# A change to a kernel

A Trainium2 kernel in Tile for eight cores. Each change is traced through the code before it is run; then its result is given, and at the end why.

## The reference

~~~python
import numpy as np
import jax
import jax.numpy as jnp
def _softmax(x, axis=-1):
    return jax.nn.softmax(x, axis=axis)
def _gelu(x):
    return jax.nn.gelu(x, approximate=True)
def _silu(x):
    return jax.nn.silu(x)
def _sigmoid(x):
    return jax.nn.sigmoid(x)
def _layernorm(x, axis=-1, eps=1e-05):
    m = jnp.mean(x, axis=axis, keepdims=True)
    v = jnp.var(x, axis=axis, keepdims=True)
    return (x - m) / jnp.sqrt(v + eps)
def _scatter_add(tgt, idx, src, axis=0):
    return tgt.at[idx].add(src)
def _segment_sum(src, seg, n):
    return jax.ops.segment_sum(src, seg, n)
kernel_name = 'mk_adj_ffn_d1_adj_r2_e3c1ee'
def setup_float32(seed: int=0):
    np.random.seed(seed)
    _w = jnp.asarray
    def _rec_inputs():
        import jax
        import jax.numpy as jnp
        _gk = jax.random.key(0)
        x = -0.0002928 + 1 * jax.random.normal(jax.random.fold_in(_gk, 1), (16, 512, 128), jnp.float32)
        _w = (1.0 + jnp.arange(512, dtype=jnp.float32)) ** (-0.5)
        _w = _w / _w.mean()
        _pij = jnp.clip(0.00390625 * _w[:, None] * _w[None, :], 0.0, 1.0)
        _a = jax.random.uniform(jax.random.fold_in(_gk, 2), (16, 512, 512)) < _pij
        _af = _a.astype(jnp.float32)
        _af = _af * jax.random.uniform(jax.random.fold_in(_gk, 3), (16, 512, 512), jnp.float32, 0.05, 0.999995)
        adj = _af
        return (x, adj)
    x, adj = _rec_inputs()
    def _L0_gnn_setup():
        import jax, jax.numpy as jnp
        import numpy as np
        B, N, D = (4, 2048, 128)
        DENSITY = 0.02
        key = jax.random.key(0)
        kx, ka1, ka2, kwt, kbt, kwh, kth = jax.random.split(key, 7)
        x = jax.random.normal(kx, (B, N, D), dtype=jnp.float32)
        mask = jax.random.uniform(ka1, (B, N, N)) < DENSITY
        vals = jax.random.uniform(ka2, (B, N, N), dtype=jnp.float32)
        adj = jnp.where(mask, vals, 0.0).astype(jnp.float32)
        s = 0.02
        W_t = s * jax.random.normal(kwt, (D, D), dtype=jnp.float32)
        b_t = s * jax.random.normal(kbt, (D,), dtype=jnp.float32)
        W_h = s * jax.random.normal(kwh, (D, D), dtype=jnp.float32)
        theta = s * jax.random.normal(kth, (D, D), dtype=jnp.float32)
        return {'x': x, 'adj': adj, 'W_t': W_t, 'b_t': b_t, 'W_h': W_h, 'theta': theta}
    _L0_gnn_all = _L0_gnn_setup()
    _L0_gnn_in = {k: v for k, v in _L0_gnn_all.items() if k in ('W_t', 'b_t', 'W_h', 'theta')}
    del _L0_gnn_all
    def _L0_ffn_setup():
        import jax, jax.numpy as jnp
        import numpy as np
        B, S, D, F, E, K = (8, 1024, 128, 512, 8, 2)
        key = jax.random.key(0)
        ks = jax.random.split(key, 10)
        s = 0.02
        return {'x': jax.random.normal(ks[0], (B, S, D), dtype=jnp.float32), 'Wr': jax.random.normal(ks[1], (D, E), dtype=jnp.float32) * s, 'W1s': jax.random.normal(ks[2], (D, F), dtype=jnp.float32) * s, 'b1s': jnp.zeros((F,), dtype=jnp.float32), 'W2s': jax.random.normal(ks[3], (F, D), dtype=jnp.float32) * s, 'b2s': jnp.zeros((D,), dtype=jnp.float32), 'W1p': jax.random.normal(ks[4], (E, D, F), dtype=jnp.float32) * s, 'b1p': jnp.zeros((E, F), dtype=jnp.float32), 'W2p': jax.random.normal(ks[5], (E, F, D), dtype=jnp.float32) * s, 'b2p': jnp.zeros((E, D), dtype=jnp.float32)}
    _L0_ffn_all = _L0_ffn_setup()
    _L0_ffn_in = {k: v for k, v in _L0_ffn_all.items() if k in ('Wr', 'W1s', 'b1s', 'W2s', 'b2s', 'W1p', 'b1p', 'W2p', 'b2p')}
    del _L0_ffn_all
    return {'x': x, 'adj': adj, 'L0_gnn_W_t': _L0_gnn_in['W_t'], 'L0_gnn_b_t': _L0_gnn_in['b_t'], 'L0_gnn_W_h': _L0_gnn_in['W_h'], 'L0_gnn_theta': _L0_gnn_in['theta'], 'L0_ffn_Wr': _L0_ffn_in['Wr'], 'L0_ffn_W1s': _L0_ffn_in['W1s'], 'L0_ffn_b1s': _L0_ffn_in['b1s'], 'L0_ffn_W2s': _L0_ffn_in['W2s'], 'L0_ffn_b2s': _L0_ffn_in['b2s'], 'L0_ffn_W1p': _L0_ffn_in['W1p'], 'L0_ffn_b1p': _L0_ffn_in['b1p'], 'L0_ffn_W2p': _L0_ffn_in['W2p'], 'L0_ffn_b2p': _L0_ffn_in['b2p']}
def reference_float32(x, adj, L0_gnn_W_t, L0_gnn_b_t, L0_gnn_W_h, L0_gnn_theta, L0_ffn_Wr, L0_ffn_W1s, L0_ffn_b1s, L0_ffn_W2s, L0_ffn_b2s, L0_ffn_W1p, L0_ffn_b1p, L0_ffn_W2p, L0_ffn_b2p):
    import jax
    import jax.numpy as jnp
    def _L0_gnn_ref(x, adj, W_t, b_t, W_h, theta):
        import jax, jax.numpy as jnp
        import numpy as np
        B, N, D = (4, 2048, 128)
        DENSITY = 0.02
        in_degrees = jnp.sum(adj, axis=-1)
        norm = jnp.power(in_degrees + 1e-06, -0.5)[..., None]
        f_hom = jnp.einsum('bnd,de->bne', x, theta) * norm
        f_hom = jnp.einsum('bnm,bmd->bnd', adj, f_hom) * norm
        f_het = jnp.einsum('bnd,de->bne', x, W_h)
        gate = jax.nn.sigmoid(jnp.einsum('bnd,de->bne', x, W_t) + b_t)
        out = gate * f_hom + (1.0 - gate) * f_het
        return jax.nn.elu(out)
    def _L0_ffn_ref(x, Wr, W1s, b1s, W2s, b2s, W1p, b1p, W2p, b2p):
        import jax, jax.numpy as jnp
        import numpy as np
        B, S, D, F, E, K = (8, 1024, 128, 512, 8, 2)
        gelu = lambda t: jax.nn.gelu(t, approximate=False)
        shared = gelu(x @ W1s + b1s) @ W2s + b2s
        rw = jax.nn.softmax(x @ Wr, axis=-1)
        topw, topi = jax.lax.top_k(rw, K)
        topw = topw / jnp.sum(topw, axis=-1, keepdims=True)
        mask = jnp.sum(jax.nn.one_hot(topi, E, dtype=topw.dtype) * topw[..., None], axis=-2)
        h = gelu(jnp.einsum('bsd,edf->bsef', x, W1p) + b1p)
        priv = jnp.einsum('bsef,efd->bsed', h, W2p) + b2p
        routed = jnp.einsum('bsed,bse->bsd', priv, mask)
        return shared + routed
    x = x + _L0_gnn_ref(_layernorm(x, axis=-1), adj, L0_gnn_W_t, L0_gnn_b_t, L0_gnn_W_h, L0_gnn_theta)
    x = x + _L0_ffn_ref(_layernorm(x, axis=-1), L0_ffn_Wr, L0_ffn_W1s, L0_ffn_b1s, L0_ffn_W2s, L0_ffn_b2s, L0_ffn_W1p, L0_ffn_b1p, L0_ffn_W2p, L0_ffn_b2p)
    return x
_drawn_inputs = setup_float32
def setup_float32(seed=0):
    import zlib
    import numpy as np
    out = dict(_drawn_inputs(seed))
    spreads = {'L0_ffn_b1s': (0.0, 0.8),
     'L0_ffn_b2s': (0.0, 0.8),
     'L0_ffn_b1p': (0.0, 0.8),
     'L0_ffn_b2p': (0.0, 2.0)}
    factors = {'L0_gnn_b_t': 5.716,
     'L0_gnn_W_h': 8.0,
     'L0_ffn_Wr': 8.0,
     'L0_ffn_W1s': 8.0,
     'L0_ffn_W2s': 8.0,
     'L0_ffn_W1p': 8.0,
     'L0_ffn_W2p': 8.0}
    for name, (base, spread) in spreads.items():
        noise = np.random.default_rng([zlib.crc32(name.encode()), seed]).standard_normal(out[name].shape)
        drawn = base * np.exp(spread * noise) if base else spread * noise
        out[name] = jnp.asarray(drawn.astype(out[name].dtype))
    for name, factor in factors.items():
        out[name] = (out[name] * factor).astype(out[name].dtype)
    return out
def setup_inputs():
    return {k: jnp.asarray(v).astype(jnp.bfloat16) for k, v in setup_float32(0).items()}
def reference(**inputs):
    out = reference_float32(**{k: v.astype(jnp.float32) for k, v in inputs.items()})
    return jax.tree.map(lambda v: v.astype(jnp.bfloat16), out)
~~~

## The kernel

This version passes the check below.

~~~python
from contextlib import ExitStack
import concourse.bass as bass
import concourse.tile as tile
from concourse import mybir
from concourse.masks import make_identity
F32 = mybir.dt.float32
BF = mybir.dt.bfloat16
ACTF = mybir.ActivationFunctionType
OP = mybir.AluOpType
PE = mybir.EngineType.PE
def input_shard_spec():
    ax = ("core_a", "core_b", "hbm")
    return {"x": (ax, None, None), "adj": (ax, None, None)}
def kernel(tc, ins, outs):
    nc = tc.nc
    out = outs[0]
    with ExitStack() as es:
        cst = es.enter_context(tc.tile_pool(name="cst", bufs=1))
        wrk = es.enter_context(tc.tile_pool(name="wrk", bufs=2))
        hp = es.enter_context(tc.tile_pool(name="hp", bufs=2))
        ps1 = es.enter_context(tc.psum_pool(name="ps1", bufs=4))
        ps2 = es.enter_context(tc.psum_pool(name="ps2", bufs=2))
        ones = cst.tile([128, 512], BF, name="ones")
        nc.vector.memset(ones[:], 1.0)
        ident = cst.tile([128, 128], BF, name="ident")
        make_identity(nc, ident[:])
        neghalf = cst.tile([128, 4], F32, name="neghalf")
        nc.vector.memset(neghalf[:], -0.5)
        x_sb = cst.tile([128, 8, 128], BF, name="x_sb")
        adj_sb = cst.tile([128, 8, 512], BF, name="adj_sb")
        wg = cst.tile([128, 3, 128], BF, name="wg")
        bt = cst.tile([1, 128], BF, name="bt")
        wr = cst.tile([128, 8], BF, name="wr")
        b1 = cst.tile([36, 128], BF, name="b1")
        b2 = cst.tile([9, 128], BF, name="b2")
        w1 = cst.tile([128, 9, 512], BF, name="w1")
        w2 = cst.tile([128, 9, 4, 128], BF, name="w2")
        def load_x(b, eng):
            eng.dma_start(out=x_sb[:, b * 4:b * 4 + 4, :], in_=ins["x"][b].rearrange("(p i) d -> p i d", i=4))
        def load_adj(b, eng):
            eng.dma_start(out=adj_sb[:, b * 4:b * 4 + 4, :], in_=ins["adj"][b].rearrange("(p i) m -> p i m", i=4))
        load_x(0, nc.scalar)
        load_adj(0, nc.sync)
        nc.scalar.dma_start(out=wg[:, 2, :], in_=ins["L0_gnn_theta"][:, :])
        load_x(1, nc.sync)
        nc.scalar.dma_start(out=wg[:, 0, :], in_=ins["L0_gnn_W_t"][:, :])
        load_adj(1, nc.sync)
        nc.scalar.dma_start(out=wg[:, 1, :], in_=ins["L0_gnn_W_h"][:, :])
        nc.sync.dma_start(out=bt[:], in_=ins["L0_gnn_b_t"][:].rearrange("(o d) -> o d", o=1))
        nc.sync.dma_start(out=wr[:], in_=ins["L0_ffn_Wr"][:, :])
        nc.sync.dma_start(out=b1[0:32, :], in_=ins["L0_ffn_b1p"][:, :].rearrange("e (t f) -> (e t) f", f=128))
        nc.sync.dma_start(out=b1[32:36, :], in_=ins["L0_ffn_b1s"][:].rearrange("(t f) -> t f", f=128))
        nc.sync.dma_start(out=w1[:, 0:2, :], in_=ins["L0_ffn_W1p"][0:2].rearrange("e d f -> d e f"))
        nc.sync.dma_start(out=w1[:, 8, :], in_=ins["L0_ffn_W1s"][:, :])
        nc.sync.dma_start(out=w2[:, 0:2, :, :].rearrange("p e t d -> p (e t) d"), in_=ins["L0_ffn_W2p"][0:2].rearrange("e (t p) d -> p (e t) d", p=128))
        nc.sync.dma_start(out=w2[:, 8, :, :], in_=ins["L0_ffn_W2s"][:, :].rearrange("(t p) d -> p t d", p=128))
        nc.sync.dma_start(out=b2[0:8, :], in_=ins["L0_ffn_b2p"][:, :])
        nc.sync.dma_start(out=b2[8:9, :], in_=ins["L0_ffn_b2s"][:].rearrange("(o d) -> o d", o=1))
        for lo, hi in ((2, 5), (5, 8)):
            nc.sync.dma_start(out=w1[:, lo:hi, :], in_=ins["L0_ffn_W1p"][lo:hi].rearrange("e d f -> d e f"))
            nc.sync.dma_start(out=w2[:, lo:hi, :, :].rearrange("p e t d -> p (e t) d"), in_=ins["L0_ffn_W2p"][lo:hi].rearrange("e (t p) d -> p (e t) d", p=128))
        adjT = cst.tile([128, 2, 4, 512], BF, name="adjT")
        xn = cst.tile([128, 8, 128], BF, name="xn")
        xnT = cst.tile([128, 8, 128], BF, name="xnT")
        xn2 = cst.tile([128, 8, 128], BF, name="xn2")
        xn2T = cst.tile([128, 8, 128], BF, name="xn2T")
        x1 = cst.tile([128, 8, 128], F32, name="x1")
        mask = cst.tile([128, 8, 9], F32, name="mask")
        nc.vector.memset(mask[:], 1.0)
        maskb = cst.tile([128, 8, 9], BF, name="maskb")
        maskT = cst.tile([9, 8, 128], BF, name="maskT")
        warm = ps2.tile([128, 512], F32, name="warm", tag="q")
        for _ in range(9):
            nc.tensor.matmul(warm[:], lhsT=ones[:, 0:128], rhs=ones[:], start=True, stop=True)
        def layernorm(src, dst, t0, nt):
            st = wrk.tile([128, nt, 6], F32, name="st")
            mv = wrk.tile([128, nt, 2], F32, name="mv")
            for i in range(nt):
                nc.vector.bn_stats(out=st[:, i, :], in_=src[:, t0 + i, :])
            for i in range(nt):
                nc.vector.bn_aggr(out=mv[:, i, :], in_=st[:, i, :])
            ve = wrk.tile([128, nt], F32, name="ve")
            nc.vector.tensor_scalar(out=ve[:], in0=mv[:, :, 1], scalar1=1e-5, scalar2=None, op0=OP.add)
            rs = wrk.tile([128, nt], F32, name="rs")
            nc.gpsimd.tensor_tensor(out=rs[:], in0=ve[:], in1=neghalf[:, 0:nt], op=OP.pow)
            for i in range(nt):
                nc.vector.tensor_scalar(out=dst[:, t0 + i, :], in0=src[:, t0 + i, :], scalar1=mv[:, i, 0:1], scalar2=rs[:, i:i + 1], op0=OP.subtract, op1=OP.mult)
        def transp(src, dst, t0, nt):
            pt = ps1.tile([128, nt, 128], BF, name="pt", tag="p")
            for i in range(nt):
                nc.tensor.transpose(pt[:, i, :], src[:, t0 + i, :], ident[:])
            nc.vector.tensor_copy(dst[:, t0:t0 + nt, :], pt[:])
        def gnn_front(b):
            t0 = b * 4
            layernorm(x_sb, xn, t0, 4)
            for mt in range(4):
                pa = ps1.tile([128, 4, 128], BF, name="pa", tag="p")
                for i in range(4):
                    nc.tensor.transpose(pa[:, i, :], adj_sb[:, t0 + i, mt::4], ident[:])
                if mt % 2 == 0:
                    nc.scalar.copy(adjT[:, b, mt, :], pa[:].rearrange("p i n -> p (i n)"))
                else:
                    nc.vector.tensor_copy(adjT[:, b, mt, :], pa[:].rearrange("p i n -> p (i n)"))
            transp(xn, xnT, t0, 4)
            pd = ps1.tile([128, 4], F32, name="pd", tag="p")
            for i in range(4):
                for mt in range(4):
                    nc.tensor.matmul(pd[:, i:i + 1], lhsT=adjT[:, b, mt, i * 128:(i + 1) * 128], rhs=ones[:, 0:1], start=(mt == 0), stop=(mt == 3))
            dg = wrk.tile([128, 4], F32, name="dg")
            nc.vector.tensor_scalar(out=dg[:], in0=pd[:], scalar1=1e-6, scalar2=None, op0=OP.add)
            nrm = wrk.tile([128, 4], F32, name="nrm")
            nc.gpsimd.tensor_tensor(out=nrm[:], in0=dg[:], in1=neghalf[:], op=OP.pow)
            hnrm = wrk.tile([128, 4], F32, name="hnrm")
            nc.gpsimd.tensor_scalar(out=hnrm[:], in0=nrm[:], scalar1=0.5, scalar2=0.0, op0=OP.mult, op1=OP.add)
            pz = ps1.tile([128, 4, 128], F32, name="pz", tag="p")
            for i in range(4):
                nc.tensor.matmul(pz[:, i, :], lhsT=xnT[:, t0 + i, :], rhs=wg[:, 2, :], start=True, stop=True)
            z = wrk.tile([128, 4, 128], BF, name="z")
            for i in range(4):
                if i % 2 == 0:
                    nc.vector.tensor_scalar(out=z[:, i, :], in0=pz[:, i, :], scalar1=nrm[:, i:i + 1], scalar2=None, op0=OP.mult)
                else:
                    nc.scalar.mul(z[:, i, :], pz[:, i, :], nrm[:, i:i + 1])
            pth = ps2.tile([128, 4, 256], F32, name="pth", tag="q")
            for i in range(4):
                nc.tensor.matmul(pth[:, i, :], lhsT=xnT[:, t0 + i, :], rhs=wg[:, 0:2, :].rearrange("p k d -> p (k d)"), start=True, stop=False)
                nc.tensor.matmul(pth[:, i, 0:128], lhsT=ones[0:1, 0:128], rhs=bt[:], start=False, stop=True)
            tg = wrk.tile([128, 4, 128], F32, name="tg")
            nc.scalar.activation(tg[:], pth[:, :, 0:128], ACTF.Tanh, scale=0.5)
            a2 = wrk.tile([128, 4, 128], F32, name="a2")
            nc.vector.scalar_tensor_tensor(out=a2[:], in0=tg[:], scalar=1.0, in1=pth[:, :, 128:256], op0=OP.subtract, op1=OP.mult)
            gn = wrk.tile([128, 4, 128], F32, name="gn")
            for i in range(4):
                nc.gpsimd.tensor_scalar(out=gn[:, i, :], in0=tg[:, i, :], scalar1=1.0, scalar2=hnrm[:, i:i + 1], op0=OP.add, op1=OP.mult)
            return z, a2, gn
        def gnn_back(b, z, a2, gn, g0, ng):
            t0 = b * 4 + g0
            ph = ps1.tile([128, ng, 128], F32, name="ph", tag="p")
            for i in range(ng):
                for mt in range(4):
                    n0 = (g0 + i) * 128
                    nc.tensor.matmul(ph[:, i, :], lhsT=adjT[:, b, mt, n0:n0 + 128], rhs=z[:, mt, :], start=(mt == 0), stop=(mt == 3))
            gh = wrk.tile([128, ng, 128], F32, name="gh")
            nc.vector.tensor_tensor(out=gh[:], in0=ph[:], in1=gn[:, g0:g0 + ng, :], op=OP.mult)
            o = wrk.tile([128, ng, 128], F32, name="o")
            nc.vector.scalar_tensor_tensor(out=o[:], in0=a2[:, g0:g0 + ng, :], scalar=-0.5, in1=gh[:], op0=OP.mult, op1=OP.add)
            rr = wrk.tile([128, ng, 128], F32, name="rr")
            nc.vector.tensor_scalar(out=rr[:], in0=o[:], scalar1=0.0, scalar2=None, op0=OP.min)
            ee = wrk.tile([128, ng, 128], F32, name="ee")
            nc.scalar.activation(ee[:], rr[:], ACTF.Exp)
            pp = wrk.tile([128, ng, 128], F32, name="pp")
            nc.vector.scalar_tensor_tensor(out=pp[:], in0=o[:], scalar=0.0, in1=x_sb[:, t0:t0 + ng, :], op0=OP.max, op1=OP.add)
            nc.vector.scalar_tensor_tensor(out=x1[:, t0:t0 + ng, :], in0=ee[:], scalar=-1.0, in1=pp[:], op0=OP.add, op1=OP.add)
            layernorm(x1, xn2, t0, ng)
            transp(xn2, xn2T, t0, ng)
        def route(b):
            t0 = b * 4
            pl = ps1.tile([128, 4, 8], F32, name="pl", tag="p")
            for i in range(4):
                nc.tensor.matmul(pl[:, i, :], lhsT=xn2T[:, t0 + i, :], rhs=wr[:], start=True, stop=True)
            top = wrk.tile([128, 4, 8], F32, name="top")
            lg = wrk.tile([128, 4, 8], F32, name="lg")
            nc.vector.tensor_copy(lg[:], pl[:])
            for i in range(4):
                nc.vector.max(out=top[:, i, :], in_=lg[:, i, :])
            sm = wrk.tile([128, 4, 1], F32, name="sm")
            nc.vector.tensor_tensor(out=sm[:], in0=top[:, :, 0:1], in1=top[:, :, 1:2], op=OP.add)
            sel = wrk.tile([128, 4, 8], F32, name="sel")
            nc.vector.tensor_tensor(out=sel[:], in0=lg[:], in1=top[:, :, 1:2].to_broadcast([128, 4, 8]), op=OP.is_ge)
            dl = wrk.tile([128, 4, 8], F32, name="dl")
            nc.vector.scalar_tensor_tensor(out=dl[:], in0=sm[:].to_broadcast([128, 4, 8]), scalar=-0.5, in1=lg[:], op0=OP.mult, op1=OP.add)
            td = wrk.tile([128, 4, 8], F32, name="td")
            nc.scalar.activation(td[:], dl[:], ACTF.Tanh)
            sl2 = wrk.tile([128, 4, 8], F32, name="sl2")
            nc.vector.tensor_scalar(out=sl2[:], in0=sel[:], scalar1=0.5, scalar2=None, op0=OP.mult)
            nc.vector.scalar_tensor_tensor(out=mask[:, t0:t0 + 4, 0:8], in0=td[:], scalar=1.0, in1=sl2[:], op0=OP.add, op1=OP.mult)
            nc.vector.tensor_copy(maskb[:, t0:t0 + 4, :], mask[:, t0:t0 + 4, :])
            pm = ps1.tile([9, 4, 128], BF, name="pm", tag="p")
            for i in range(4):
                nc.tensor.transpose(pm[:, i, :], maskb[:, t0 + i, :], ident[:])
            nc.vector.tensor_copy(maskT[:, t0:t0 + 4, :], pm[:])
        f0 = gnn_front(0)
        gnn_back(0, *f0, 0, 4)
        f1 = gnn_front(1)
        b1T = cst.tile([128, 36], F32, name="b1T")
        pb = ps1.tile([128, 36], BF, name="pb", tag="p")
        nc.tensor.transpose(pb[:], b1[:], ident[0:36, 0:36])
        nc.vector.tensor_copy(b1T[:], pb[:])
        route(0)
        gnn_back(1, *f1, 0, 4)
        route(1)
        acc = x1
        fin = cst.tile([128, 8, 128], BF, name="fin")
        every = [cst.tile([128, 8, 512], BF, name=f"every{b}") for b in range(2)]
        def mm1_steps(e, blocks, hh):
            steps = []
            if len(blocks) == 2:
                for ft in range(4):
                    def step(ft=ft):
                        phh = ps2.tile([128, 1024], F32, name="phh", tag="q")
                        for c in range(2):
                            nc.tensor.matmul(phh[:, c * 512:(c + 1) * 512], lhsT=w1[:, e, ft * 128:(ft + 1) * 128], rhs=xn2T[:, c * 4:c * 4 + 4, :].rearrange("p i n -> p (i n)"), start=True, stop=True)
                        nc.scalar.activation(hh[:, ft, :], phh[:], ACTF.Gelu, bias=b1T[:, e * 4 + ft:e * 4 + ft + 1])
                    steps.append(step)
            else:
                c = blocks[0]
                for fp in range(2):
                    def step(fp=fp):
                        phh = ps2.tile([128, 1024], F32, name="phh", tag="q")
                        for k in range(2):
                            ft = fp * 2 + k
                            nc.tensor.matmul(phh[:, k * 512:(k + 1) * 512], lhsT=w1[:, e, ft * 128:(ft + 1) * 128], rhs=xn2T[:, c * 4:c * 4 + 4, :].rearrange("p i n -> p (i n)"), start=True, stop=True)
                        for k in range(2):
                            ft = fp * 2 + k
                            nc.scalar.activation(hh[:, ft, c * 512:(c + 1) * 512], phh[:, k * 512:(k + 1) * 512], ACTF.Gelu, bias=b1T[:, e * 4 + ft:e * 4 + ft + 1])
                    steps.append(step)
            return steps
        def mm2_steps(e, blocks, hh, last):
            steps = []
            for c in blocks:
                cell = {}
                for i in range(4):
                    def step(c=c, i=i, cell=cell):
                        if i == 0:
                            cell["py"] = ps1.tile([128, 4, 128], F32, name="py", tag="p")
                        py = cell["py"]
                        t = c * 4 + i
                        for ft in range(4):
                            nc.tensor.matmul(py[:, i, :], lhsT=hh[:, ft, t * 128:(t + 1) * 128], rhs=w2[:, e, ft, :], start=(ft == 0), stop=(ft == 3 and e < 8))
                        if e == 8:
                            nc.tensor.matmul(py[:, i, :], lhsT=maskT[:, t, :], rhs=b2[:], start=False, stop=True)
                            if i == 3:
                                nc.vector.tensor_tensor(out=acc[:, c * 4:c * 4 + 4, :], in0=py[:], in1=acc[:, c * 4:c * 4 + 4, :], op=OP.add)
                        else:
                            dst = fin if last else acc
                            nc.vector.scalar_tensor_tensor(out=dst[:, t, :], in0=py[:, i, :], scalar=mask[:, t, e:e + 1], in1=acc[:, t, :], op0=OP.mult, op1=OP.add)
                    steps.append(step)
            return steps
        def ship(b):
            with tc.collective(replica_groups=[list(range(8))], shared_outs=[every[b][:]], sems=1) as cc:
                (recv,) = cc.sems
                inc = cc.remote_dma_broadcast_einops(every[b][:], fin[:, b * 4:b * 4 + 4, :].rearrange("p t d -> p (t d)"), remote_sem=recv, repeat="R p f -> S p R f")
                cc.wait_inc(recv, inc, acquire=[every[b][:]])
            nc.sync.dma_start(out=out[:, :, :].rearrange("(r b) (p i) d -> b p r (i d)", i=4, b=2)[b], in_=every[b][:])
        units = [(0, [0], 0), (8, [0], 0)] + [(e, [0, 1], 0) for e in range(1, 6)] + [(6, [0], 0), (7, [0], 1)] + [(0, [1], 0), (8, [1], 0), (6, [1], 0), (7, [1], 1)]
        prev = []
        prev_last = None
        for e, blocks, last in units + [(None, [], 0)]:
            if e is None:
                s1, s2 = [], []
            else:
                hh = hp.tile([128, 4, 1024], BF, name="hh")
                s1 = mm1_steps(e, blocks, hh)
                s2 = mm2_steps(e, blocks, hh, last)
            n1, n2 = len(s1), len(prev)
            done = 0
            for k in range(n1):
                s1[k]()
                want = (k + 1) * n2 // n1
                for q in range(done, want):
                    prev[q]()
                done = want
            for q in range(done, n2):
                prev[q]()
            if prev_last is not None:
                ship(prev_last)
            prev = s2
            prev_last = blocks[0] if last else None
~~~

## The check

Each version is built for the chip and then run in the instruction-level simulator with its race detector on. The run must end, and the outputs must be finite and agree with the reference within bounds. A version can fail by a data race, a semaphore race, a deadlock, NaN or inf, wrong values, a read of memory that it has not written, or a refusal by the build. The simulator fills memory that was never written with NaN and refuses most reads of bytes that still belong to an earlier tile. Tile gives a tile its slot at its first write; tiles of one tag take their slots in the order in which the code first writes them, while other ready work may be reordered; a deadlock over slots is found when the kernel is built.

## Change 1, to the kernel above

~~~diff
--- before.py
+++ after.py
@@ -26,6 +26,9 @@
         make_identity(nc, ident[:])
         neghalf = cst.tile([128, 4], F32, name="neghalf")
         nc.vector.memset(neghalf[:], -0.5)
+        eps = cst.tile([128, 2], F32, name="eps")
+        nc.vector.memset(eps[:, 0:1], 1e-5)
+        nc.vector.memset(eps[:, 1:2], 1e-6)
         x_sb = cst.tile([128, 8, 128], BF, name="x_sb")
         adj_sb = cst.tile([128, 8, 512], BF, name="adj_sb")
         wg = cst.tile([128, 3, 128], BF, name="wg")
@@ -72,122 +75,253 @@
         warm = ps2.tile([128, 512], F32, name="warm", tag="q")
         for _ in range(9):
             nc.tensor.matmul(warm[:], lhsT=ones[:, 0:128], rhs=ones[:], start=True, stop=True)
-        def layernorm(src, dst, t0, nt):
-            st = wrk.tile([128, nt, 6], F32, name="st")
-            mv = wrk.tile([128, nt, 2], F32, name="mv")
-            for i in range(nt):
-                nc.vector.bn_stats(out=st[:, i, :], in_=src[:, t0 + i, :])
-            for i in range(nt):
-                nc.vector.bn_aggr(out=mv[:, i, :], in_=st[:, i, :])
-            ve = wrk.tile([128, nt], F32, name="ve")
-            nc.vector.tensor_scalar(out=ve[:], in0=mv[:, :, 1], scalar1=1e-5, scalar2=None, op0=OP.add)
-            rs = wrk.tile([128, nt], F32, name="rs")
-            nc.gpsimd.tensor_tensor(out=rs[:], in0=ve[:], in1=neghalf[:, 0:nt], op=OP.pow)
-            for i in range(nt):
-                nc.vector.tensor_scalar(out=dst[:, t0 + i, :], in0=src[:, t0 + i, :], scalar1=mv[:, i, 0:1], scalar2=rs[:, i:i + 1], op0=OP.subtract, op1=OP.mult)
-        def transp(src, dst, t0, nt):
+        rsd = cst.tile([128, 8], F32, name="rsd")
+        nrm = cst.tile([128, 8], F32, name="nrm")
+        hnrm = cst.tile([128, 8], F32, name="hnrm")
+        st = cst.tile([128, 8, 6], F32, name="st")
+        mv = cst.tile([128, 8, 2], F32, name="mv")
+        vd = cst.tile([128, 8, 2], F32, name="vd")
+        nmr = cst.tile([128, 8], F32, name="nmr")
+        deg = cst.tile([128, 8], F32, name="deg")
+        xm1 = cst.tile([128, 8, 128], F32, name="xm1")
+        z = cst.tile([128, 8, 128], BF, name="z")
+        tg = cst.tile([128, 8, 128], F32, name="tg")
+        a2 = cst.tile([128, 8, 128], F32, name="a2")
+        gn = cst.tile([128, 8, 128], F32, name="gn")
+        gh = cst.tile([128, 8, 128], F32, name="gh")
+        oo = cst.tile([128, 8, 128], F32, name="oo")
+        ee = cst.tile([128, 8, 128], F32, name="ee")
+        ppx = cst.tile([128, 8, 128], F32, name="ppx")
+        st2 = cst.tile([128, 8, 6], F32, name="st2")
+        mv2 = cst.tile([128, 8, 2], F32, name="mv2")
+        ve2 = cst.tile([128, 8], F32, name="ve2")
+        rs2 = cst.tile([128, 8], F32, name="rs2")
+        nm2 = cst.tile([128, 8], F32, name="nm2")
+        junk = cst.tile([128, 512], BF, name="junk")
+        V, S, G, T = nc.vector, nc.scalar, nc.gpsimd, nc.tensor
+        hold = {}
+        def stats(b):
+            for t in range(b * 4, b * 4 + 4):
+                V.bn_stats(out=st[:, t, :], in_=x_sb[:, t, :])
+            for t in range(b * 4, b * 4 + 4):
+                V.bn_aggr(out=mv[:, t, :], in_=st[:, t, :])
+        def degrees(t):
+            V.tensor_scalar(out=junk[:], in0=adj_sb[:, t, :], scalar1=1.0, scalar2=0.0, op0=OP.mult, op1=OP.add, accum_out=deg[:, t:t + 1])
+        def apply_v(t):
+            V.tensor_scalar(out=xn[:, t, :], in0=x_sb[:, t, :], scalar1=mv[:, t, 0:1], scalar2=rsd[:, t:t + 1], op0=OP.subtract, op1=OP.mult)
+        def apply_s(t):
+            S.activation(xn[:, t, :], x_sb[:, t, :], ACTF.Identity, bias=nmr[:, t:t + 1], scale=rsd[:, t:t + 1])
+        def shift(b):
+            V.scalar_tensor_tensor(out=nmr[:, b * 4:b * 4 + 4], in0=mv[:, b * 4:b * 4 + 4, 0], scalar=-1.0, in1=rsd[:, b * 4:b * 4 + 4], op0=OP.mult, op1=OP.mult)
+        def adj_t(b, mt):
+            pa = ps1.tile([128, 4, 128], BF, name="pa", tag="p")
+            for i in range(4):
+                T.transpose(pa[:, i, :], adj_sb[:, b * 4 + i, mt::4], ident[:])
+            hold["pa", b, mt] = pa
+        def adj_c(b, mt, eng):
+            src = hold["pa", b, mt][:].rearrange("p i n -> p (i n)")
+            if eng is S:
+                S.copy(adjT[:, b, mt, :], src)
+            else:
+                V.tensor_copy(adjT[:, b, mt, :], src)
+        def trans(src, dst, t0, nt):
             pt = ps1.tile([128, nt, 128], BF, name="pt", tag="p")
             for i in range(nt):
-                nc.tensor.transpose(pt[:, i, :], src[:, t0 + i, :], ident[:])
-            nc.vector.tensor_copy(dst[:, t0:t0 + nt, :], pt[:])
-        def gnn_front(b):
-            t0 = b * 4
-            layernorm(x_sb, xn, t0, 4)
-            for mt in range(4):
-                pa = ps1.tile([128, 4, 128], BF, name="pa", tag="p")
-                for i in range(4):
-                    nc.tensor.transpose(pa[:, i, :], adj_sb[:, t0 + i, mt::4], ident[:])
-                if mt % 2 == 0:
-                    nc.scalar.copy(adjT[:, b, mt, :], pa[:].rearrange("p i n -> p (i n)"))
-                else:
-                    nc.vector.tensor_copy(adjT[:, b, mt, :], pa[:].rearrange("p i n -> p (i n)"))
-            transp(xn, xnT, t0, 4)
-            pd = ps1.tile([128, 4], F32, name="pd", tag="p")
-            for i in range(4):
+                T.transpose(pt[:, i, :], src[:, t0 + i, :], ident[:])
+            V.tensor_copy(dst[:, t0:t0 + nt, :], pt[:])
+        def hom(b):
+            pz = ps1.tile([128, 4, 128], F32, name="pz", tag="p")
+            for i in range(4):
+                T.matmul(pz[:, i, :], lhsT=xnT[:, b * 4 + i, :], rhs=wg[:, 2, :], start=True, stop=True)
+            hold["pz", b] = pz
+        def zscale(b, i, eng):
+            t = b * 4 + i
+            if eng is V:
+                V.tensor_scalar(out=z[:, t, :], in0=hold["pz", b][:, i, :], scalar1=nrm[:, t:t + 1], scalar2=None, op0=OP.mult)
+            else:
+                S.mul(z[:, t, :], hold["pz", b][:, i, :], nrm[:, t:t + 1])
+        def gates(b):
+            pth = ps2.tile([128, 4, 256], F32, name="pth", tag="q")
+            for i in range(4):
+                T.matmul(pth[:, i, :], lhsT=xnT[:, b * 4 + i, :], rhs=wg[:, 0:2, :].rearrange("p k d -> p (k d)"), start=True, stop=False)
+                T.matmul(pth[:, i, 0:128], lhsT=ones[0:1, 0:128], rhs=bt[:], start=False, stop=True)
+            hold["pth", b] = pth
+        def tanh_g(b):
+            S.activation(tg[:, b * 4:b * 4 + 4, :], hold["pth", b][:, :, 0:128], ACTF.Tanh, scale=0.5)
+        def het(b):
+            V.scalar_tensor_tensor(out=a2[:, b * 4:b * 4 + 4, :], in0=tg[:, b * 4:b * 4 + 4, :], scalar=1.0, in1=hold["pth", b][:, :, 128:256], op0=OP.subtract, op1=OP.mult)
+        def gnorm(t):
+            G.tensor_scalar(out=gn[:, t, :], in0=tg[:, t, :], scalar1=1.0, scalar2=hnrm[:, t:t + 1], op0=OP.add, op1=OP.mult)
+        def agg(b, h):
+            ph = ps1.tile([128, 2, 128], F32, name="ph", tag="p")
+            for i in range(2):
+                n0 = (h * 2 + i) * 128
                 for mt in range(4):
-                    nc.tensor.matmul(pd[:, i:i + 1], lhsT=adjT[:, b, mt, i * 128:(i + 1) * 128], rhs=ones[:, 0:1], start=(mt == 0), stop=(mt == 3))
-            dg = wrk.tile([128, 4], F32, name="dg")
-            nc.vector.tensor_scalar(out=dg[:], in0=pd[:], scalar1=1e-6, scalar2=None, op0=OP.add)
-            nrm = wrk.tile([128, 4], F32, name="nrm")
-            nc.gpsimd.tensor_tensor(out=nrm[:], in0=dg[:], in1=neghalf[:], op=OP.pow)
-            hnrm = wrk.tile([128, 4], F32, name="hnrm")
-            nc.gpsimd.tensor_scalar(out=hnrm[:], in0=nrm[:], scalar1=0.5, scalar2=0.0, op0=OP.mult, op1=OP.add)
-            pz = ps1.tile([128, 4, 128], F32, name="pz", tag="p")
-            for i in range(4):
-                nc.tensor.matmul(pz[:, i, :], lhsT=xnT[:, t0 + i, :], rhs=wg[:, 2, :], start=True, stop=True)
-            z = wrk.tile([128, 4, 128], BF, name="z")
-            for i in range(4):
-                if i % 2 == 0:
-                    nc.vector.tensor_scalar(out=z[:, i, :], in0=pz[:, i, :], scalar1=nrm[:, i:i + 1], scalar2=None, op0=OP.mult)
-                else:
-                    nc.scalar.mul(z[:, i, :], pz[:, i, :], nrm[:, i:i + 1])
-            pth = ps2.tile([128, 4, 256], F32, name="pth", tag="q")
-            for i in range(4):
-                nc.tensor.matmul(pth[:, i, :], lhsT=xnT[:, t0 + i, :], rhs=wg[:, 0:2, :].rearrange("p k d -> p (k d)"), start=True, stop=False)
-                nc.tensor.matmul(pth[:, i, 0:128], lhsT=ones[0:1, 0:128], rhs=bt[:], start=False, stop=True)
-            tg = wrk.tile([128, 4, 128], F32, name="tg")
-            nc.scalar.activation(tg[:], pth[:, :, 0:128], ACTF.Tanh, scale=0.5)
-            a2 = wrk.tile([128, 4, 128], F32, name="a2")
-            nc.vector.scalar_tensor_tensor(out=a2[:], in0=tg[:], scalar=1.0, in1=pth[:, :, 128:256], op0=OP.subtract, op1=OP.mult)
-            gn = wrk.tile([128, 4, 128], F32, name="gn")
-            for i in range(4):
-                nc.gpsimd.tensor_scalar(out=gn[:, i, :], in0=tg[:, i, :], scalar1=1.0, scalar2=hnrm[:, i:i + 1], op0=OP.add, op1=OP.mult)
-            return z, a2, gn
-        def gnn_back(b, z, a2, gn, g0, ng):
-            t0 = b * 4 + g0
-            ph = ps1.tile([128, ng, 128], F32, name="ph", tag="p")
-            for i in range(ng):
-                for mt in range(4):
-                    n0 = (g0 + i) * 128
-                    nc.tensor.matmul(ph[:, i, :], lhsT=adjT[:, b, mt, n0:n0 + 128], rhs=z[:, mt, :], start=(mt == 0), stop=(mt == 3))
-            gh = wrk.tile([128, ng, 128], F32, name="gh")
-            nc.vector.tensor_tensor(out=gh[:], in0=ph[:], in1=gn[:, g0:g0 + ng, :], op=OP.mult)
-            o = wrk.tile([128, ng, 128], F32, name="o")
-            nc.vector.scalar_tensor_tensor(out=o[:], in0=a2[:, g0:g0 + ng, :], scalar=-0.5, in1=gh[:], op0=OP.mult, op1=OP.add)
-            rr = wrk.tile([128, ng, 128], F32, name="rr")
-            nc.vector.tensor_scalar(out=rr[:], in0=o[:], scalar1=0.0, scalar2=None, op0=OP.min)
-            ee = wrk.tile([128, ng, 128], F32, name="ee")
-            nc.scalar.activation(ee[:], rr[:], ACTF.Exp)
-            pp = wrk.tile([128, ng, 128], F32, name="pp")
-            nc.vector.scalar_tensor_tensor(out=pp[:], in0=o[:], scalar=0.0, in1=x_sb[:, t0:t0 + ng, :], op0=OP.max, op1=OP.add)
-            nc.vector.scalar_tensor_tensor(out=x1[:, t0:t0 + ng, :], in0=ee[:], scalar=-1.0, in1=pp[:], op0=OP.add, op1=OP.add)
-            layernorm(x1, xn2, t0, ng)
-            transp(xn2, xn2T, t0, ng)
+                    T.matmul(ph[:, i, :], lhsT=adjT[:, b, mt, n0:n0 + 128], rhs=z[:, b * 4 + mt, :], start=(mt == 0), stop=(mt == 3))
+            hold["ph", b, h] = ph
+        def half(b, h):
+            return slice(b * 4 + h * 2, b * 4 + h * 2 + 2)
+        def mix(b, h):
+            s = half(b, h)
+            V.tensor_tensor(out=gh[:, s, :], in0=hold["ph", b, h][:], in1=gn[:, s, :], op=OP.mult)
+        def osum(b, h):
+            s = half(b, h)
+            V.scalar_tensor_tensor(out=oo[:, s, :], in0=a2[:, s, :], scalar=-0.5, in1=gh[:, s, :], op0=OP.mult, op1=OP.add)
+        def expo(b, h):
+            s = half(b, h)
+            S.activation(ee[:, s, :], oo[:, s, :], ACTF.Exp)
+        def relux(b, h):
+            s = half(b, h)
+            V.scalar_tensor_tensor(out=ppx[:, s, :], in0=oo[:, s, :], scalar=0.0, in1=xm1[:, s, :], op0=OP.max, op1=OP.add)
+        def resid(b, h):
+            s = half(b, h)
+            V.scalar_tensor_tensor(out=x1[:, s, :], in0=ee[:, s, :], scalar=1.0, in1=ppx[:, s, :], op0=OP.min, op1=OP.add)
+        def stats2(b, h):
+            s = half(b, h)
+            for t in range(s.start, s.stop):
+                V.bn_stats(out=st2[:, t, :], in_=x1[:, t, :])
+            for t in range(s.start, s.stop):
+                V.bn_aggr(out=mv2[:, t, :], in_=st2[:, t, :])
+            V.tensor_scalar(out=ve2[:, s], in0=mv2[:, s, 1], scalar1=1e-5, scalar2=None, op0=OP.add)
+            G.tensor_tensor(out=rs2[:, s], in0=ve2[:, s], in1=neghalf[:, 0:2], op=OP.pow)
+        def apply2(b, h):
+            s = half(b, h)
+            t = s.start
+            V.scalar_tensor_tensor(out=nm2[:, t:t + 1], in0=mv2[:, t, 0:1], scalar=-1.0, in1=rs2[:, t:t + 1], op0=OP.mult, op1=OP.mult)
+            V.tensor_scalar(out=xn2[:, t + 1, :], in0=x1[:, t + 1, :], scalar1=mv2[:, t + 1, 0:1], scalar2=rs2[:, t + 1:t + 2], op0=OP.subtract, op1=OP.mult)
+            S.activation(xn2[:, t, :], x1[:, t, :], ACTF.Identity, bias=nm2[:, t:t + 1], scale=rs2[:, t:t + 1])
+        def trans2(b, h):
+            trans(xn2, xn2T, b * 4 + h * 2, 2)
         def route(b):
             t0 = b * 4
             pl = ps1.tile([128, 4, 8], F32, name="pl", tag="p")
             for i in range(4):
-                nc.tensor.matmul(pl[:, i, :], lhsT=xn2T[:, t0 + i, :], rhs=wr[:], start=True, stop=True)
+                T.matmul(pl[:, i, :], lhsT=xn2T[:, t0 + i, :], rhs=wr[:], start=True, stop=True)
             top = wrk.tile([128, 4, 8], F32, name="top")
             lg = wrk.tile([128, 4, 8], F32, name="lg")
-            nc.vector.tensor_copy(lg[:], pl[:])
-            for i in range(4):
-                nc.vector.max(out=top[:, i, :], in_=lg[:, i, :])
+            V.tensor_copy(lg[:], pl[:])
+            for i in range(4):
+                V.max(out=top[:, i, :], in_=lg[:, i, :])
             sm = wrk.tile([128, 4, 1], F32, name="sm")
-            nc.vector.tensor_tensor(out=sm[:], in0=top[:, :, 0:1], in1=top[:, :, 1:2], op=OP.add)
+            V.tensor_tensor(out=sm[:], in0=top[:, :, 0:1], in1=top[:, :, 1:2], op=OP.add)
             sel = wrk.tile([128, 4, 8], F32, name="sel")
-            nc.vector.tensor_tensor(out=sel[:], in0=lg[:], in1=top[:, :, 1:2].to_broadcast([128, 4, 8]), op=OP.is_ge)
+            V.tensor_tensor(out=sel[:], in0=lg[:], in1=top[:, :, 1:2].to_broadcast([128, 4, 8]), op=OP.is_ge)
             dl = wrk.tile([128, 4, 8], F32, name="dl")
-            nc.vector.scalar_tensor_tensor(out=dl[:], in0=sm[:].to_broadcast([128, 4, 8]), scalar=-0.5, in1=lg[:], op0=OP.mult, op1=OP.add)
+            V.scalar_tensor_tensor(out=dl[:], in0=sm[:].to_broadcast([128, 4, 8]), scalar=-0.5, in1=lg[:], op0=OP.mult, op1=OP.add)
             td = wrk.tile([128, 4, 8], F32, name="td")
-            nc.scalar.activation(td[:], dl[:], ACTF.Tanh)
+            S.activation(td[:], dl[:], ACTF.Tanh)
             sl2 = wrk.tile([128, 4, 8], F32, name="sl2")
-            nc.vector.tensor_scalar(out=sl2[:], in0=sel[:], scalar1=0.5, scalar2=None, op0=OP.mult)
-            nc.vector.scalar_tensor_tensor(out=mask[:, t0:t0 + 4, 0:8], in0=td[:], scalar=1.0, in1=sl2[:], op0=OP.add, op1=OP.mult)
-            nc.vector.tensor_copy(maskb[:, t0:t0 + 4, :], mask[:, t0:t0 + 4, :])
+            V.tensor_scalar(out=sl2[:], in0=sel[:], scalar1=0.5, scalar2=None, op0=OP.mult)
+            V.scalar_tensor_tensor(out=mask[:, t0:t0 + 4, 0:8], in0=td[:], scalar=1.0, in1=sl2[:], op0=OP.add, op1=OP.mult)
+            V.tensor_copy(maskb[:, t0:t0 + 4, :], mask[:, t0:t0 + 4, :])
             pm = ps1.tile([9, 4, 128], BF, name="pm", tag="p")
             for i in range(4):
-                nc.tensor.transpose(pm[:, i, :], maskb[:, t0 + i, :], ident[:])
-            nc.vector.tensor_copy(maskT[:, t0:t0 + 4, :], pm[:])
-        f0 = gnn_front(0)
-        gnn_back(0, *f0, 0, 4)
-        f1 = gnn_front(1)
+                T.transpose(pm[:, i, :], maskb[:, t0 + i, :], ident[:])
+            V.tensor_copy(maskT[:, t0:t0 + 4, :], pm[:])
         b1T = cst.tile([128, 36], F32, name="b1T")
+        es.enter_context(tc.manual_schedule(engines={PE, mybir.EngineType.Activation, mybir.EngineType.DVE, mybir.EngineType.Pool}))
+        stats(0)
+        adj_t(0, 0)
+        adj_t(0, 1)
+        S.activation(vd[:, 0:4, 0], mv[:, 0:4, 1], ACTF.Sqrt, bias=eps[:, 0:1])
+        adj_c(0, 0, S)
+        V.reciprocal(out=rsd[:, 0:4], in_=vd[:, 0:4, 0])
+        shift(0)
+        apply_v(0)
+        apply_s(2)
+        apply_v(1)
+        apply_s(3)
+        adj_t(0, 2)
+        adj_t(0, 3)
+        for t in range(4):
+            degrees(t)
+        trans(xn, xnT, 0, 4)
+        adj_c(0, 1, S)
+        S.activation(vd[:, 0:4, 1], deg[:, 0:4], ACTF.Sqrt, bias=eps[:, 1:2])
+        V.reciprocal(out=nrm[:, 0:4], in_=vd[:, 0:4, 1])
+        G.tensor_scalar(out=hnrm[:, 0:4], in0=nrm[:, 0:4], scalar1=0.5, scalar2=0.0, op0=OP.mult, op1=OP.add)
+        hom(0)
+        adj_c(0, 2, V)
+        adj_c(0, 3, V)
+        gates(0)
+        for i in range(4):
+            zscale(0, i, V if i % 2 == 0 else S)
+        agg(0, 0)
+        tanh_g(0)
+        stats(1)
+        agg(0, 1)
+        V.tensor_scalar(out=vd[:, 4:8, 0], in0=mv[:, 4:8, 1], scalar1=1e-5, scalar2=None, op0=OP.add)
+        G.tensor_tensor(out=rsd[:, 4:8], in0=vd[:, 4:8, 0], in1=neghalf[:], op=OP.pow)
+        het(0)
+        for t in range(4):
+            gnorm(t)
+        for mt in range(4):
+            adj_t(1, mt)
+        for mt in range(4):
+            adj_c(1, mt, S)
+        for t in range(0, 4):
+            G.tensor_scalar(out=xm1[:, t, :], in0=x_sb[:, t, :], scalar1=1.0, scalar2=-1.0, op0=OP.mult, op1=OP.add)
+        mix(0, 0)
+        osum(0, 0)
+        shift(1)
+        degrees(4)
+        expo(0, 0)
+        apply_s(4)
+        apply_s(5)
+        apply_s(6)
+        apply_s(7)
+        mix(0, 1)
+        osum(0, 1)
+        expo(0, 1)
+        relux(0, 0)
+        degrees(5)
+        relux(0, 1)
+        resid(0, 0)
+        degrees(6)
+        resid(0, 1)
+        stats2(0, 0)
+        degrees(7)
+        V.tensor_scalar(out=vd[:, 4:8, 1], in0=deg[:, 4:8], scalar1=1e-6, scalar2=None, op0=OP.add)
+        stats2(0, 1)
+        G.tensor_tensor(out=nrm[:, 4:8], in0=vd[:, 4:8, 1], in1=neghalf[:], op=OP.pow)
+        G.tensor_scalar(out=hnrm[:, 4:8], in0=nrm[:, 4:8], scalar1=0.5, scalar2=0.0, op0=OP.mult, op1=OP.add)
+        trans(xn, xnT, 4, 4)
+        hom(1)
+        gates(1)
+        apply2(0, 0)
+        trans2(0, 0)
+        tanh_g(1)
+        apply2(0, 1)
+        trans2(0, 1)
+        for i in range(4):
+            zscale(1, i, V if i % 2 == 0 else S)
+        het(1)
+        for t in range(4, 8):
+            gnorm(t)
+        for t in range(4, 8):
+            G.tensor_scalar(out=xm1[:, t, :], in0=x_sb[:, t, :], scalar1=1.0, scalar2=-1.0, op0=OP.mult, op1=OP.add)
+        agg(1, 0)
+        agg(1, 1)
         pb = ps1.tile([128, 36], BF, name="pb", tag="p")
-        nc.tensor.transpose(pb[:], b1[:], ident[0:36, 0:36])
-        nc.vector.tensor_copy(b1T[:], pb[:])
+        T.transpose(pb[:], b1[:], ident[0:36, 0:36])
+        V.tensor_copy(b1T[:], pb[:])
         route(0)
-        gnn_back(1, *f1, 0, 4)
+        mix(1, 0)
+        osum(1, 0)
+        mix(1, 1)
+        expo(1, 0)
+        osum(1, 1)
+        relux(1, 0)
+        expo(1, 1)
+        resid(1, 0)
+        relux(1, 1)
+        stats2(1, 0)
+        resid(1, 1)
+        stats2(1, 1)
+        apply2(1, 0)
+        trans2(1, 0)
+        apply2(1, 1)
+        trans2(1, 1)
         route(1)
         acc = x1
         fin = cst.tile([128, 8, 128], BF, name="fin")
~~~

### Trace

1. The diff, in order.
 - New `eps` [128,2]: column 0 is 1e-5, column 1 is 1e-6.
 - `layernorm`, `gnn_front` and `gnn_back` go. Their `wrk` tiles become whole-kernel `cst` tiles indexed by t in 0..7 (`st`, `mv`, `vd`, `rsd`, `nrm`, `z`, `tg`, `ee`, `ppx`, ...), plus `junk`.
 - Degrees come from `accum_out` on the Vector engine; the `pd` matmuls go.
 - Block 0 uses Sqrt plus `reciprocal` in place of `pow`; block 1 keeps `pow`.
 - Half the normalisations move to Identity activations with `nmr`/`nm2`.
 - ELU changes: the `rr` minimum goes, `expo` reads `oo` directly, and `resid` applies `OP.min` with 1.0; `xm1` carries x-1.
 - `ph` becomes two tiles of 2x128 per block, tag "p".
 - `manual_schedule` fixes the order of PE, Activation, DVE and Pool to the code.

2. `eps`. The two memsets write both columns before `bias=eps[:, 0:1]` and `bias=eps[:, 1:2]` read them. Closed by those lines.

3. Who writes each new buffer?
 - `stats(0)` writes `mv[:, 0:4]`; Sqrt writes `vd[:, 0:4, 0]`; `reciprocal` writes `rsd[:, 0:4]`; `shift(0)` writes `nmr[:, 0:4]`; then `apply_s(2)` reads them.
 - For t=4..7, `stats(1)`, the `vd[:, 4:8, 0]` add and the Pool `pow` precede `shift(1)` and `apply_s(4..7)`.
 - `deg[:, 4:8]` is complete after `degrees(7)`, just before its add.
 - `xm1[:, 0:4]` is written before `relux(0, 0)`; `xm1[:, 4:8]` before `relux(1, 0)`.
 - In `apply2`, `nm2[:, t]` is written for even t only, and only that column is read.
 No read precedes its writer.

4. Are the degrees of the right rows? `adj_sb[p, t, m]` holds row 4p+i, and summing 512 elements gives one value per partition p and tile t. The old `pd[:, i]` put row 4p+i on the same partition. With scalars 1.0 and 0.0 the elements are unchanged, and `deg` is fp32. `z[:, b * 4 + mt, :]` pairs with columns 4q+mt of `adj_t`. The values match.

5. Engine legality. Pool touches only `nrm`, `hnrm`, `tg`, `gn`, `rs2`, `ve2`, `x_sb` and `xm1`, all SBUF. The `het` operation has one PSUM input, `pth`; `mix` has one, `ph`. The Trainium skill on PSUM bars Pool from PSUM and allows VectorE one PSUM tensor input; both hold. Identity activations take [128,1] bias and scale.

6. Slots of tag "p" (4). Writes 1-4 are `pa` for mt 0..3; `pt` needs one freed by `adj_c(0, 0, S)`, which waits only for the transposes. `pz` takes the next, after `adj_c(0, 1, S)`. `ph` for (0,0) and (0,1) use slots released by Vector copies placed before `zscale`.
 Middle: `adj_t(1, 0..3)` with both `ph` live leaves two slots. A further one comes from `adj_c(1, 0, S)` or `mix(0, 0)`. Scalar reaches `adj_c(1, 0, S)` after `tanh_g(0)`; Vector reaches `mix(0, 0)` after `het(0)` and `gnorm`. Neither needs `adj_t(1, 2)`.
 Late: `ph` (1,0), `ph` (1,1), `pb`, `pl` fill four; `pm` needs one. `mix(1, 0)` comes after `route(0)` on Vector, so a strict rotation would close a cycle there. But the allocator takes from a pool of free slots, and `V.tensor_copy(b1T[:], pb[:])` and `V.tensor_copy(lg[:], pl[:])` come first. No cycle follows.

7. Tag "q" (2): `warm`, `pth` for block 0, then `pth` for block 1. `warm` has no reader and ends with its matmuls; `gates(1)` finds a slot. In the unit loop each third `phh` waits for the first one's Gelu, and Scalar order follows the code. `hh` of unit k+2 is first written after all mm2 steps of unit k stand on the PE queue. Closed.

8. Cross-engine order with fixed queues. V `relux(0, 1)` precedes `resid(0, 0)`, which needs `expo(0, 0)`; Scalar's `expo(0, 1)` needs `osum(0, 1)`, placed earlier on Vector. In the second half, `resid(1, 0)` follows `expo(1, 1)` in the code, and `osum(1, 1)` precedes both. PE order `hom(1)`, `gates(1)`, `trans2(0, 0)` needs `apply2(0, 0)`, independent of `tanh_g(1)`. No circular wait appears.

9. Does the new ELU hold for large o? Algebra: min(exp(o),1) + max(o,0) + x - 1 equals x + elu(o). Overflow remains to be tested: fp32 exp exceeds its range above about 88.7. The removed line `op0=OP.min` with 0.0 bounded the Exp input; `S.activation(ee[:, s, :], oo[:, s, :], ACTF.Exp)` has no bound.
 Size of o: expected edges of row n are 0.0039 * w_n * 512 = 2 * w_n. The weights' mean is about 0.086, so the last rows have w near 0.51, about 1 edge; near a third of them have none. Their norm is (1e-6)^-0.5 = 1000. `theta` is 0.02 * normal and not scaled by `factors`; f = xn @ theta has deviation 0.02 * sqrt(128) = 0.226. So `z` for an edgeless row has deviation about 226.
 Such a node still has incoming edges, since `adj` is drawn without symmetry. A row n whose only edge, of value 0.5, goes there gets 0.5 * 226 * 1.41 = 160, and about 80 after the gate near 0.5. That is one standard deviation; thousands of such edges times 128 columns pass 88.7 often, on every core very likely.

10. What becomes of it? `ee` holds +inf at those elements; `OP.min` with 1.0 turns inf into 1, and `ppx` is finite, so `x1` and the output would be right. The infinity stands in SBUF as an instruction's result. The Trainium skill on ScalarE gives exp(+Inf) as +Inf and names a high-saturation cubic, but does not state the overflow result for finite inputs. The failure list names NaN or inf; the printed lines do not show whether an intermediate is inspected.

11. Forecast. Buffers, slots and orders close. The one fault met on every schedule is the unbounded Exp, in `expo(0, 0)` and its three fellows. If intermediate values are inspected, the run stops there with inf; if only outputs are, the minimum hides it and the version passes. The first is taken as likelier, with a smaller residue on the `pm` slot of step 6.

Verdict before the run: it produces NaN or inf (chance of passing: 39 in 100).

### Result

The version produced NaN or inf.

~~~text
concourse.bass_interp.WorkerFailure: Worker process crashed during simulation: 1 (exit code 1), 2 (exit code 1), 3 (exit code 1), 4 (exit code 1), 5 (exit code 1), 6 (exit code 1), 7 (exit code 1), 8 (exit code 1)
Worker 1 raised bass_rust.NonfiniteError: dt.float32@oo_185_set:[[1024, 128], [1, 256]]_acted has 492 nonfinite elements, 1.50146484375%
(The other workers' errors are in this exception's `raised`, and on stderr.)
~~~

## Trying a fix

Step 9 found this fault. Worker 1's `oo_185_set` is the Exp input in `expo`: `[[1024, 128], [1, 256]]` is one half of `oo`, 32768 elements, and 492 nonfinite results are 1.50146484375%. The bound at zero must come before Exp; the helper serves all four halves.

~~~diff
--- before.py
+++ after.py
@@ -170,5 +170,6 @@
         def expo(b, h):
             s = half(b, h)
-            S.activation(ee[:, s, :], oo[:, s, :], ACTF.Exp)
+            V.tensor_scalar(out=ee[:, s, :], in0=oo[:, s, :], scalar1=0.0, scalar2=None, op0=OP.min)
+            S.activation(ee[:, s, :], ee[:, s, :], ACTF.Exp)
         def relux(b, h):
             s = half(b, h)
~~~

Exp now receives at most zero and yields at most one, while `relux` still reads the unclipped `oo`. `ee` is reused, so no bytes are added. Each of the four new Vector instructions follows its own `osum` on that queue, so no circular wait arises, and no PSUM slot changes. The build already passed its slot check. The remaining risk is a later fault, such as wrong values or a race, that the stop at Exp hid. Chance of passing: 88 in 100.

The patched version passed the check.

The pass confirms that bounding the Exp input removes the infinity; which value a chip's Exp would give was not run. The patch cures the fault and gives up the dropped Vector minimum. It leaves `OP.min` in `resid`, now redundant; `gh`, which `osum` has already read, could also hold the bound. "one half of `oo`" is wrong: 32768 elements are half a block, a quarter of `oo`, which has 128 by 1024.

## Why change 1 failed

The deciding rule comes from the message and the code: the simulator rejects non-finite values in an activation's result, even when a later instruction would remove them. Before the change, the `rr` minimum with 0.0 stood in front of Exp and kept its result at or below one.

On a chip only the checker objects: `resid` takes `OP.min` with 1.0 of `ee`, turning +inf into 1. What Exp returns on overflow was not run.

The trace in hindsight. Step 9 decided it. The result settles step 10's doubt: intermediates are inspected. The patched version keeps the tag order of step 6 and was built, so the residue on `pm` is settled too: no cycle.

Step 1, "Half the normalisations move": 10 of 16 tiles do, two plus four for `xn` and four for `xn2`. "Block 0 uses Sqrt plus `reciprocal` in place of `pow`" holds for its first layernorm and its degrees; its second layernorm keeps `pow` in `stats2`.

Step 5, "Pool touches only `nrm`, `hnrm`, `tg`, `gn`, `rs2`, `ve2`, `x_sb` and `xm1`": the `G` calls also touch `rsd`, `vd` and `neghalf`, all SBUF.

Step 9, "thousands of such edges": by estimate about 22 single-edge rows per block (about 150 rows with one edge, of which about 15% lead to an edgeless row) fit the description, about 350 over 16 blocks. About 11 per half-block, with 128 columns and about 13% above the limit, gives near 190. Rows with several edges, at least one of them to an edgeless row, add to that, so 492 is of the expected order.

Step 6, "which waits only for the transposes": under the fixed order `adj_c(0, 0, S)` also stands behind the Sqrt of `mv` on the Scalar queue. That Sqrt needs only `stats(0)` and `eps`, so no cycle closes.

To carry over. When an ELU rewrite moves the clamp from before Exp to after it, work out the largest Exp input from the data's extremes, here edgeless rows with norm 1000. If it can pass about 88.7, clamp before Exp: the simulator rejects the infinite intermediate even where a later minimum would hide it.
